# A change to a kernel

A Trainium2 kernel in raw Bass. Each change is traced through the code before it is run; then its result is given, and at the end why.

## The inputs

From the reference program:

~~~python
kernel_name = 'mk_seq_preln_d1_jaxref_r2_0b256b'
~~~

The reference program's inputs, by name, type and shape:

~~~text
L0_attn_x: float32 [8, 2048, 512]
L0_attn_A_log: float32 [512, 16]
L0_attn_D: float32 [512]
L0_attn_x_proj_w: float32 [96, 512]
L0_attn_dt_proj_w: float32 [512, 64]
L0_attn_dt_proj_b: float32 [512]
L0_ffn_weight_q: int8 [512, 512]
L0_ffn_weight_scale: float32 [512]
L0_ffn_bias: float32 [512]
~~~

## The kernel

This version passes the check below. Parts that the changes do not touch are left out, as marked.

~~~python
import concourse.bass as bass
from concourse import mybir
# ... lines 3 to 63 stand in the diff
    bf16 = mybir.dt.bfloat16
    int32 = mybir.dt.int32
    int64 = mybir.dt.int64
    ALU = mybir.AluOpType
    ACT = mybir.ActivationFunctionType
    B, LB, D, NS = x.shape[0], 2048, 512, 16
    L = 512
    T = L // 128
# ... lines 72 to 84 stand in the diff
    ctx = ExitStack()
    with ctx:
        def sb(name, shape, dt=fp32):
            return ctx.enter_context(nc.sbuf_tensor(name, shape, dt))
        def ps(name, shape, dt=fp32):
            return ctx.enter_context(nc.psum_tensor(name, shape, dt))
        def sem(name):
            return ctx.enter_context(nc.semaphore(name))
        X = [sb(f"X{i}", [128, T, D]) for i in range(NX)]
        XN = [sb(f"XN{i}", [128, T, D]) for i in range(2)]
        DEL = [sb(f"DEL{i}", [128, KB, L]) for i in range(2)]
        CB = sb("CB", [128, 4 * NG, L])
        XT = sb("XT", [128, KB, L])
        XP = sb("XP", [97, L])
# ... lines 99 to 115 stand in the diff
        wds = sb("wds", [97, D])
        al = sb("al", [128, KB, NS])
        ae = sb("ae", [128, KB, NS])
        an = sb("an", [128, KB, NS])
        dd = sb("dd", [128, KB, 128])
# ... lines 121 to 126 stand in the diff
        PQ = ps("PQ", [128, 512])
# ... lines 128 to 134 stand in the diff
        s_zd = sem("s_zd")
        s_ae = sem("s_ae")
        s_an = sem("s_an")
        s_wb = sem("s_wb")
# ... lines 139 to 148 stand in the diff
        s_exp = sem("s_exp")
# ... lines 150 to 158 stand in the diff
        s_xp = sem("s_xp")
        s_xpe = sem("s_xpe")
        s_bct = sem("s_bct")
        s_bce = sem("s_bce")
        s_dt = sem("s_dt")
        s_del = sem("s_del")
# ... lines 165 to 178 stand in the diff
        block = ctx.enter_context(nc.Block())
        def bank(p, i):
# ... lines 181 to 199 stand in the diff
        def _(sp):
            def load(p):
                i = p % NX
                if p >= NX:
                    sp.wait_ge(s_ax[(p - NX) % 2], 16 * ((p - NX) // 2 + 1))
                    sp.wait_ge(s_c, T * (p - NX + 1))
                sp.dma_start(X[i][:, :, :], xf[p * L:(p + 1) * L, :].rearrange("(t p) d -> p t d", p=128))\
                  .then_inc(s_xl[i], 16)
# ... lines 208 to 210 left out
            def store_c(p):
# ... lines 212 to 215 left out
                sp.dma_start(cs[p % 2], XP[80:96, :]).then_inc(s_cs, 16)
            def load_c(p, q):
                sp.wait_ge(s_cs, 16 * (p + 1))
                i = 4 * p + q
                if i >= NG:
                    sp.wait_ge(s_mul, 4 * (i - NG) + 4)
                sp.dma_start(CB[:, 4 * (i % NG):4 * (i % NG) + 4, :],
                             cs[p % 2, 4 * q:4 * q + 4, :].partition_broadcast(128)).then_inc(s_cb[i % NG], 16)
            def store_g(p):
                sp.wait_ge(s_bce, p + 1)
# ... lines 226 to 250 stand in the diff
            sp.dma_start(al[:, :, :], a_log.rearrange("(k p) n -> p k n", p=128)).then_inc(s_w, 16)
            sp.dma_start(dks[:, :], d_skip).then_inc(s_w, 16)
# ... lines 253 to 260 stand in the diff
            sp.dma_start(wsb[:, :], ws.partition_broadcast(128)).then_inc(s_w2, 16)
# ... lines 262 to 311 stand in the diff
                    gp.wait_ge(s_scan, 4 * (s + 1))
# ... lines 313 to 344 stand in the diff
            act.wait_ge(s_w, 80)
            act.activation(ae[:, :, :], al[:, :, :], ACT.Exp).then_inc(s_ae, 1)
            def decay(k, i):
                n, g = divmod(i, KB)
                s = NS * k + n
                if n == 0:
                    act.wait_ge(s_del, KB * k + g + 1)
                    if k == 0:
                        act.wait_ge(s_an, 1)
                if g == 0 and s >= NA:
# ... lines 355 to 366 stand in the diff
                        act.wait_ge(s_tb, 4 * scaled_unit(m - ND) + 4)
# ... lines 368 to 380 stand in the diff
                if g == 0 and p >= 1:
                    act.wait_ge(s_dy, T * p)
                act.activation(XT[:, g, :], bank(p, g)[:, :], ACT.Copy).then_inc(s_xe, 1)
            def xp_out(p):
                act.wait_ge(s_xp, p + 1)
                if p >= 1:
                    act.wait_ge(s_dt, KB * p)
                    act.wait_ge(s_cs, 16 * p)
                act.activation(XP[0:96, :], PM[0:96, :], ACT.Copy).then_inc(s_xpe, 1)
            def bc_out(p):
                act.wait_ge(s_bct, p + 1)
                if p >= 2:
                    act.wait_ge(s_dgs, 16 * NDG * (p - 1))
                act.activation(BC[p % 2][:, :, :], PM[:, :].rearrange("p (t e) -> p t e", t=T)[:, :, 64:80],
                               ACT.Copy).then_inc(s_bce, 1)
            def delta(p, g):
                act.wait_ge(s_dt, KB * p + g + 1)
                if g == 0 and p >= 2:
# ... lines 399 to 410 stand in the diff
                if j == 0 and p >= 1:
# ... lines 412 to 430 stand in the diff
                if u >= 2:
                    pe.wait_ge(s_scan, u - 1)
# ... lines 433 to 439 stand in the diff
                i.then_inc(s_tb, 1)
            def th(k, i):
# ... lines 442 to 448 stand in the diff
                    else:
                        pe.wait_ge(s_dd, KB)
                    for g in range(KB):
                        i = pe.matmul(Y[j][:, g * 128:(g + 1) * 128], XT[:, g, j * 128:(j + 1) * 128], dd[:, g, :],
                                      start=(g == 0), stop=False, skip_group_check=True)
                    i.then_inc(s_dy, 1)
                for g in range(KB):
                    i = pe.matmul(Y[j][:, g * 128:(g + 1) * 128], A[s % NA][:, g, j * 128:(j + 1) * 128], idf[:, :],
                                  is_transpose=True, start=False, stop=(n == NS - 1), skip_group_check=True)
                i.then_inc(s_th, 1)
            def x_t(p, g):
                if g == 0:
                    pe.wait_ge(s_xn, T * (p + 1))
                    if p >= 1:
                        pe.wait_ge(s_du, T * p)
                elif p:
                    pe.wait_ge(s_xe, KB * p + g)
                for j in range(T):
                    i = pe.transpose(bank(p, g)[:, j * 128:(j + 1) * 128], XN[p % 2][:, j, g * 128:(g + 1) * 128],
# ... lines 468 to 477 stand in the diff
            def b_c(p):
                pe.wait_ge(s_xpe, p + 1)
                for j in range(T):
                    i = pe.transpose(PM[:, j * 128:j * 128 + 96], XP[0:96, j * 128:(j + 1) * 128], idf[0:96, 0:96])
# ... lines 482 to 490 stand in the diff
                  .then_inc(s_dt, 1)
            def dl_t(p, j):
                if j == 0:
                    pe.wait_ge(s_del, KB * (p + 1))
                elif p:
                    pe.wait_ge(s_du, T * p + j)
                for g in range(KB):
                    i = pe.transpose(bank(p, j)[:, g * 128:(g + 1) * 128], DEL[p % 2][:, g, j * 128:(j + 1) * 128],
                                     idf[:, :])
# ... lines 500 to 519 stand in the diff
                    i = pe.matmul(bank_q(p, j)[:, :], QT[:, j, g, :], wqb[:, g, :], start=(g == 0), stop=(g == KB - 1))
                i.then_inc(s_mm, 1)
            run(x_t=x_t, x_p=x_p, d_t=d_t, b_c=lambda p, i: b_c(p), dl_t=dl_t, q_t=q_t, q_mm=q_mm, tb=tb, th=th)
        @block.vector
        def _(dve):
            def weights(p):
                if p:
                    return
                dve.wait_ge(s_w2, 64)
                for h, stage in enumerate((C, DB[2])):
                    low = stage[:, :, :].rearrange("p t d -> p (t d)").bitcast(int32)\
                        .rearrange("p (k o two) -> p k o two", k=2, two=2)[:, :, :, 0]
                    dve.tensor_copy(wqb[:, 2 * h:2 * h + 2, :], low).then_inc(s_wb, 1)
            def scan(k, i):
# ... lines 534 to 536 left out
                dve.wait_ge(s_tb, 4 * s + g + 1)
                init = 0.0
                if k % CPB:
                    if g == 0:
                        dve.wait_ge(s_car, car_done(s - NS))
                    init = CAR[:, n, g:g + 1]
                dve.tensor_tensor_scan(A[s % NA][:, g, :], A[s % NA][:, g, :], PB[(4 * s + g) % 2][:, :], init,
# ... lines 544 to 587 stand in the diff
    import numpy as _np
    import concourse.bacc as _bacc
    from concourse import mybir as _mybir
# ... lines 591 to 595 left out
    for name, a in zip(_INS, host):
        a = _np.ascontiguousarray(a)
        if a.dtype.kind in "iu":
            a = a.astype(_np.int64)
        arrays[f"in_{name}"] = a
# ... lines 601 to 607 stand in the diff
~~~

## The check

Each version is built for the chip and then run in the instruction-level simulator with its race detector on. The run must end, and the outputs must be finite and agree with the reference within bounds. A version can fail by a data race, a semaphore race, a deadlock, NaN or inf, wrong values, a read of memory that it has not written, or a refusal by the build. The simulator fills memory that was never written with NaN and refuses most reads of bytes that still belong to an earlier tile.

## Change 1, to the kernel above

~~~diff
--- before.py
+++ after.py
@@ -3,61 +3,117 @@
 from contextlib import ExitStack
 PERIOD = 1000
 PLACES = {
-        "act_b": (-28, -18, -12, -8, 17, 28, 30, 35, 37, 38, 40, 47, 104, 109, 116, 131, 148, 149, 189, 191,
-        220, 268, 300, 314, 338, 353, 363, 382, 385, 387, 408, 427, 438, 473, 560, 601, 622, 625, 634, 654,
-        658, 666, 669, 672, 714, 719, 746, 763, 766, 792, 863, 921),
-        "add_c": (2111,),
-        "add_x": (1592,),
-        "amax": (1358, 1423, 1458, 1504),
-        "ascale": (1580,),
-        "b_c": (-449,),
-        "bc_out": (-467,),
-        "carry": (75, 217, 288, 341, 416, 500, 516, 584, 604, 674, 696, 744, 833, 841, 977, 1058),
-        "centre": (1405, 1411, 1461, 1535),
-        "d_t": (-399, -349, -296, -284),
-        "decay": (-61, -53, -50, 10, 31, 32, 33, 36, 37, 53, 62, 86, 86, 102, 104, 106, 111, 113, 117, 132,
-        153, 179, 185, 249, 250, 251, 253, 363, 372, 381, 382, 413, 447, 452, 457, 470, 470, 484, 495, 510,
-        514, 519, 528, 530, 581, 582, 597, 620, 626, 684, 696, 710, 716, 720, 726, 727, 730, 736, 741, 758,
-        772, 854, 892, 922),
-        "delta": (-373, -336, -329, -319),
-        "dl_t": (-270, -236, -186, -169),
-        "du": (-290, -241, -229, -218),
-        "gather": (1068, 1131, 1168, 1171),
-        "load": (-3287,),
-        "load_c": (-941, -936, -810, -775),
-        "load_g": (-1166,),
-        "magic": (1569, 1633, 1645, 1680),
-        "put_bias": (-946,),
-        "q_mm": (1846, 1896, 2056, 2070),
-        "q_t": (1605, 1722, 1752, 1801),
-        "qt_out": (1668, 1682, 1697, 1734),
-        "rstd0": (-1295,),
-        "rstd1": (1393,),
-        "scale_out": (1821, 1924, 1994, 2035),
-        "scales": (1507,),
-        "scan": (-44, -27, -26, -15, 29, 46, 50, 51, 68, 105, 106, 119, 122, 123, 135, 163, 169, 178, 242,
-        248, 270, 270, 270, 317, 329, 329, 345, 364, 382, 400, 423, 479, 497, 504, 507, 509, 513, 539, 539,
-        548, 561, 565, 565, 566, 577, 608, 673, 679, 729, 768, 769, 769, 780, 797, 800, 831, 840, 844, 845,
-        845, 845, 846, 848, 851),
-        "stats0": (-1669, -1513, -1434, -1402),
-        "stats1": (1185, 1187, 1199, 1223),
-        "store_c": (-1902,),
-        "store_g": (-1233,),
-        "tb": (-11, 4, 32, 38, 65, 72, 72, 90, 91, 95, 100, 103, 104, 104, 106, 133, 179, 179, 237, 291, 319,
-        332, 351, 354, 361, 366, 374, 405, 422, 426, 427, 440, 475, 517, 548, 561, 568, 572, 579, 597, 605,
-        623, 628, 667, 696, 696, 704, 716, 743, 762, 782, 809, 815, 832, 837, 848, 863, 871, 892, 893, 895,
-        896, 897, 955),
-        "th": (172, 181, 200, 207, 235, 256, 272, 324, 333, 351, 359, 366, 367, 387, 401, 421, 452, 458, 466,
-        481, 498, 521, 545, 562, 564, 569, 576, 579, 613, 635, 668, 672, 689, 697, 712, 717, 775, 796, 796,
-        802, 817, 819, 855, 871, 890, 892, 893, 894, 908, 990, 993, 1014, 1037, 1068, 1070, 1079, 1080, 1088,
-        1090, 1091, 1094, 1095, 1097, 1121),
-        "times_c": (128, 238, 339, 359, 416, 503, 574, 600, 634, 679, 736, 766, 891, 942, 1053, 1067),
-        "weights": (-1320,),
-        "x_p": (-644, -603, -575, -568),
-        "x_t": (-812, -694, -675, -659),
-        "xn": (-899, -890, -874, -835),
-        "xp_out": (-510,),
-        "xt_out": (-751, -747, -746, -707),
+        "act_b": (-99, -85, -58, -28, -26, -17, -17, 16, 36, 51, 69, 85, 141, 169, 176, 179, 205, 254, 256,
+        287, 292, 326, 328, 352, 358, 365, 379, 407, 472, 498, 516, 519, 580, 597, 633, 649, 689, 692, 710,
+        738, 791, 793, 821, 852),
+        "add_c": (2096,),
+        "add_x": (1123,),
+        "aggr0": (-1133,),
+        "amax": (1488,),
+        "ascale": (1265,),
+        "b_c": (-467,),
+        "bc_out": (-461,),
+        "carry": (56, 129, 192, 240, 288, 326, 366, 438, 546, 603, 682, 765, 796, 840, 922, 985),
+        "centre": (1485, 1494, 1505, 1520),
+        "d_t": (-422, -344, -316, -303),
+        "decay": (-129, -102, -69, -51, -22, -9, 22, 28, 34, 82, 85, 107, 133, 135, 141, 141, 144, 149, 160,
+        185, 200, 203, 208, 219, 226, 278, 283, 295, 319, 324, 342, 360, 377, 405, 417, 435, 477, 483, 534,
+        535, 541, 542, 543, 560, 561, 564, 566, 567, 716, 729, 752, 756, 756, 777, 783, 791, 795, 799, 799,
+        799, 806, 811, 818, 846),
+        "delta": (-423, -364, -318, -306),
+        "dl_t": (-278, -123, -114, -82),
+        "du": (-130, -120, -87, -56),
+        "eps0": (-1155,),
+        "gather": (1097, 1110, 1201, 1216),
+        "last_c": (-547,),
+        "last_q": (-2102, -2088, -2059, -2041),
+        "load": (-2805,),
+        "load_c": (-776, -718, -701, -693),
+        "load_g": (-902, -754, -725, -668, -574),
+        "put_bias": (-1952,),
+        "q_mm": (1959, 2057, 2082, 2106),
+        "q_t": (1784, 1816, 1879, 1918),
+        "qt_out": (1793, 1842, 1897, 1959),
+        "rstd0": (-1387,),
+        "scale_a": (2032, 2080, 2099, 2138),
+        "scale_out": (2310, 2420, 2571, 2712),
+        "scale_p": (1792, 1814, 1879, 1934),
+        "scales": (1570,),
+        "scan": (-6, 5, 10, 34, 34, 35, 54, 77, 100, 101, 114, 143, 154, 204, 209, 211, 237, 271, 293, 303,
+        332, 342, 350, 352, 359, 370, 371, 372, 378, 402, 422, 462, 543, 552, 554, 595, 597, 604, 623, 627,
+        636, 639, 639, 645, 646, 651, 685, 708, 723, 739, 740, 746, 746, 804, 857, 857, 873, 875, 909, 914,
+        941, 962, 967, 974),
+        "square": (1363, 1368, 1381, 1392),
+        "stats0": (-1917, -1621, -1357, -1333),
+        "step": (1344,),
+        "store_c": (-912,),
+        "store_g": (-1406,),
+        "tb": (-34, 7, 12, 19, 29, 51, 57, 67, 92, 97, 106, 130, 142, 172, 182, 201, 217, 223, 255, 266, 284,
+        294, 316, 328, 333, 352, 373, 377, 405, 431, 446, 469, 481, 522, 527, 529, 533, 543, 561, 592, 630,
+        632, 647, 670, 671, 694, 706, 709, 720, 731, 742, 771, 780, 786, 807, 814, 817, 851, 878, 888, 900,
+        924, 926, 947),
+        "th": (148, 185, 213, 240, 257, 264, 270, 289, 323, 343, 363, 369, 373, 411, 434, 450, 457, 472, 488,
+        505, 523, 528, 534, 536, 547, 556, 597, 618, 631, 637, 641, 650, 711, 716, 733, 740, 758, 764, 778,
+        785, 792, 809, 812, 838, 838, 865, 890, 900, 925, 933, 943, 1001, 1005, 1010, 1014, 1015, 1021, 1034,
+        1036, 1057, 1087, 1095, 1126, 1140),
+        "times_c": (-253, 72, 101, 127, 151, 152, 250, 310, 345, 514, 521, 537, 549, 614, 616, 630),
+        "var1": (1462,),
+        "weights": (-1366,),
+        "x_p": (-620, -578, -525, -479),
+        "x_t": (-864, -693, -669, -656),
+        "xn": (-949, -892, -874, -872),
+        "xp_out": (-509,),
+        "xt_out": (-758, -700, -675, -671),
+}
+FIRST = {
+        "act_b": (-679, -675, -643, -544, -540, -503, -475, -371, -341, -318, -193, -138),
+        "aggr0": (-5500,),
+        "b_c": (-3091,),
+        "bc_out": (-2061,),
+        "carry": (-253, 152),
+        "d_t": (-4057, -3794, -3682, -3363),
+        "decay": (-719, -480, -456, -432, -429, -380, -334, -225, -223, -208, -100, 32),
+        "delta": (-2880, -2862, -2825, -2797),
+        "dl_t": (-3081, -2918, -2822, -2709),
+        "du": (-3875, -3331, -3112, -3078),
+        "eps0": (-6513,),
+        "load": (-7237,),
+        "load_c": (-2222, -1463, -1309, -1273),
+        "load_g": (-2300, -1939, -1845, -1812, -1674),
+        "rstd0": (-8094,),
+        "scan": (-667, -618, -290, -285, -154, -38, 60, 85),
+        "stats0": (-5936, -5619, -5592, -5557),
+        "store_c": (-4347,),
+        "store_g": (-3613,),
+        "tb": (-2344, -2137, -2113, -2019, -1985, -1883, -1694, -1535),
+        "th": (143, 197, 203, 251),
+        "times_c": (-124, -82),
+        "x_p": (-7054, -6870, -6690, -5935),
+        "x_t": (-7743, -7243, -7118, -6722),
+        "xn": (-6091, -5950, -5859, -5396),
+        "xp_out": (-3014,),
+        "xt_out": (-5386, -4953, -4868, -4454),
+}
+LAST = {
+        "add_c": (6138,),
+        "add_x": (1980,),
+        "amax": (3967,),
+        "ascale": (3144,),
+        "centre": (2804, 3018, 4986, 5418),
+        "gather": (2572, 2995, 3162, 3324),
+        "last_c": (2219,),
+        "last_q": (5290, 5819, 5914, 6228),
+        "put_bias": (-179,),
+        "q_mm": (3288, 4113, 4210, 4391),
+        "q_t": (1829, 2140, 3268, 3990),
+        "qt_out": (5660, 5667, 5831, 6081),
+        "scale_a": (2736, 3339, 3514, 4186),
+        "scale_out": (6935, 7006, 7310, 7500),
+        "scale_p": (3070, 3880, 4173, 4915),
+        "scales": (4294,),
+        "square": (1309, 1443, 1597, 1759),
+        "step": (4625,),
+        "var1": (2394,),
 }
 def build(nc, cs, dg, x, a_log, d_skip, wxp, wdt, dt_b, wq, ws, bias, out):
     fp32 = mybir.dt.float32
@@ -72,13 +128,15 @@
     KB = D // 128
     NCH = B * LB // L
     CPB = LB // L
+    END = NCH - 1
     MAGIC = 12582912.0
     NX = 4
-    DIAG = (3, 8, 13)
+    DIAG = (2, 5, 8, 11, 14)
     SCALED = tuple(n for n in range(NS) if n not in DIAG)
+    NV = 0
     NB, NDG = len(SCALED), len(DIAG)
     W = NDG * T * 128
-    NA, ND, NG = 6, 3, 2
+    NA, ND, NG, NR = 7, 3, 2, 4
     xf = x.rearrange("b l d -> (b l) d")
     of = out.rearrange("b l d -> (b l) d")
     AX = mybir.AxisListType
@@ -99,17 +157,19 @@
         BC = [sb(f"BC{i}", [128, T, NS]) for i in range(2)]
         A = [sb(f"A{i}", [128, KB, L]) for i in range(NA)]
         DB = [sb(f"DB{i}", [128, T, D]) for i in range(ND)]
-        DG = [sb(f"DG{i}", [128, NDG, T, 128]) for i in range(2)]
+        DG = sb("DG", [128, NR, T, 128])
         CAR = sb("CAR", [128, NS, KB])
         C = sb("C", [128, T, D])
         QT = sb("QT", [128, T, KB, 128], bf16)
-        ST = [sb(f"ST{i}", [128, T, 6]) for i in range(2)]
-        MV = [sb(f"MV{i}", [128, T, 2]) for i in range(2)]
-        SM = [sb(f"SM{i}", [128, 4, T]) for i in range(2)]
-        AM = sb("AM", [128, 3, T])
+        ST = sb("ST", [128, T, 6])
+        MV = sb("MV", [128, T, 2])
+        SX = sb("SX", [128, 3, T])
+        SM = sb("SM", [128, 4, T])
+        PW = sb("PW", [128, 2, T])
+        RO = sb("RO", [128, 2, T])
+        AM = sb("AM", [128, 4, T])
         ones = sb("ones", [128, 128])
-        mhalf = sb("mhalf", [128, T])
-        magic_c = sb("magic_c", [128, 1])
+        halves = sb("halves", [128, 2, T])
         idf = sb("idf", [128, 128])
         wqb = sb("wqb", [128, KB, D], bf16)
         wxs = sb("wxs", [128, KB, 96])
@@ -121,6 +181,8 @@
         dks = sb("dks", [128, KB])
         wsb = sb("wsb", [128, D])
         bib = sb("bib", [128, D])
+        one = sb("one", [1, 128], bf16)
+        big = sb("big", [1, D], bf16)
         PB = [ps(f"PB{i}", [128, L]) for i in range(2)]
         Y = [ps(f"Y{i}", [128, D]) for i in range(T)]
         PM = ps("PM", [128, 512])
@@ -128,7 +190,7 @@
         s_w = sem("s_w")
         s_w2 = sem("s_w2")
         s_xl = [sem(f"s_xl{i}") for i in range(NX)]
-        s_cst = sem("s_cst")
+        s_x0 = [sem(f"s_x0{j}") for j in range(T)]
         s_id = sem("s_id")
         s_one = sem("s_one")
         s_zero = sem("s_zero")
@@ -139,10 +201,11 @@
         s_db = sem("s_db")
         s_car = sem("s_car")
         s_mul = sem("s_mul")
+        s_mg = sem("s_mg")
         s_cs = sem("s_cs")
         s_cb = [sem(f"s_cb{i}") for i in range(NG)]
         s_dgs = sem("s_dgs")
-        s_dgl = [sem(f"s_dgl{i}") for i in range(2)]
+        s_dgl = [sem(f"s_dgl{i}") for i in range(NR)]
         s_dd = sem("s_dd")
         s_dy = sem("s_dy")
         s_y = sem("s_y")
@@ -150,9 +213,12 @@
         s_tb = sem("s_tb")
         s_th = sem("s_th")
         s_scan = sem("s_scan")
-        s_bn = [sem(f"s_bn{i}") for i in range(2)]
-        s_ag = [sem(f"s_ag{i}") for i in range(2)]
-        s_rs = [sem(f"s_rs{i}") for i in range(2)]
+        s_bn = sem("s_bn")
+        s_ag = sem("s_ag")
+        s_nm = sem("s_nm")
+        s_sq = sem("s_sq")
+        s_rs = sem("s_rs")
+        s_st = sem("s_st")
         s_xn = sem("s_xn")
         s_xt = sem("s_xt")
         s_xe = sem("s_xe")
@@ -165,14 +231,22 @@
         s_dlt = sem("s_dlt")
         s_du = sem("s_du")
         s_c = sem("s_c")
+        s_cl = sem("s_cl")
         s_am = sem("s_am")
         s_as = sem("s_as")
+        s_pw = sem("s_pw")
         s_k = sem("s_k")
-        s_t = sem("s_t")
+        s_pv = sem("s_pv")
+        s_z = sem("s_z")
+        s_zm = sem("s_zm")
+        s_ep = sem("s_ep")
+        s_big = sem("s_big")
         s_qt = sem("s_qt")
         s_qe = sem("s_qe")
         s_mm = sem("s_mm")
         s_o = sem("s_o")
+        s_oa = sem("s_oa")
+        s_op = sem("s_op")
         s_bi = [sem(f"s_bi{i}") for i in range(2)]
         s_ax = [sem(f"s_ax{i}") for i in range(2)]
         s_ac = [sem(f"s_ac{i}") for i in range(2)]
@@ -181,19 +255,28 @@
             return PM if p else Y[i]
         def bank_q(p, j):
             return PQ if p < NCH - 1 else Y[j]
+        def place(name, i, p):
+            if p == 0 and i < len(FIRST.get(name, ())):
+                return FIRST[name][i]
+            if p == END and name in LAST:
+                return PERIOD * p + LAST[name][i]
+            return PERIOD * p + PLACES[name][i]
         def run(**tasks):
-            every = sorted((t % PERIOD, t // PERIOD, name, i) for name in tasks for i, t in enumerate(PLACES[name]))
-            late = [x[1] for x in every]
-            for k in range(min(late), NCH + max(late)):
-                for _, n, name, i in every:
-                    if 0 <= k - n < NCH:
-                        tasks[name](k - n, i)
+            for _, name, i, p in sorted((place(name, i, p), name, i, p) for name in tasks
+                                        for i in range(len(PLACES[name])) for p in range(NCH)):
+                tasks[name](p, i)
         def car_done(s):
             full, k = divmod(s + 1, NS)
             return (full - full // CPB) * NS + (k if full % CPB != CPB - 1 else 0)
         def scaled(s):
             full, k = divmod(s + 1, NS)
             return full * NB + len([n for n in SCALED if n < k])
+        def loaded(p):
+            return 16 * (p // NX + (1 if p % NX else 0))
+        def rows(p):
+            return XN[(p + 1) % 2] if p == END else C
+        def diag_unit(e):
+            return NS * (e // NDG) + DIAG[e % NDG]
         def scaled_unit(m):
             return NS * (m // NB) + SCALED[m % NB]
         @block.sync
@@ -226,25 +309,28 @@
                 if p == 0:
                     sp.wait_ge(s_zd, 32)
                 if p >= 2:
-                    sp.wait_ge(s_dgl[p % 2], 16 * (p // 2))
+                    for e in range(NDG * (p - 2), NDG * (p - 1)):
+                        sp.wait_ge(s_dgl[e % NR], 16 * (e // NR + 1))
                 diagonals = dg[p % 2, 0:128 * (W + 1)].rearrange("(p w) -> p w", w=W + 1)[:, 0:W]\
                     .rearrange("p (n j c) -> p n j c", n=NDG, c=128)
                 for d, n in enumerate(DIAG):
                     sp.dma_start(diagonals[:, d, :, 0], BC[p % 2][:, :, n], allow_slow_non_contiguous=True)\
                       .then_inc(s_dgs, 16)
-            def load_g(p):
+            def load_g(p, d):
+                e = NDG * p + d
                 sp.wait_ge(s_dgs, 16 * NDG * (p + 1))
-                if p >= 2:
-                    sp.wait_ge(s_tb, 4 * NS * (p - 1))
-                sp.dma_start(DG[p % 2][:, :, :, :],
-                             dg[p % 2, 0:128 * W].rearrange("(p n j c) -> p n j c", p=128, n=NDG, c=128))\
-                  .then_inc(s_dgl[p % 2], 16)
+                if e >= NR:
+                    sp.wait_ge(s_tb, 4 * diag_unit(e - NR) + 4)
+                sp.dma_start(DG[:, e % NR, :, :],
+                             dg[p % 2, 0:128 * W].rearrange("(p n j c) -> p n j c", p=128, n=NDG, c=128)[:, d, :, :])\
+                  .then_inc(s_dgl[e % NR], 16)
             def put_bias(p):
                 if p == 0:
                     sp.wait_ge(s_w2, 64)
                 sp.dma_start(of[p * L:(p + 1) * L, :].rearrange("(t p) d -> p t d", p=128),
                              bib[:, :].unsqueeze(1).broadcast_to([128, T, D])).then_inc(s_bi[p % 2], 16)
-            load(0)
+            for j in range(T):
+                sp.dma_start(X[0][:, j, :], xf[j * 128:(j + 1) * 128, :]).then_inc(s_x0[j], 16)
             sp.dma_start(wxs[:, :, :], wxp.rearrange("(k p) e -> p k e", p=128)).then_inc(s_w, 16)
             sp.dma_start(wds[0:64, :], wdt).then_inc(s_w, 16)
             sp.dma_start(wds[96:97, :], dt_b).then_inc(s_w, 16)
@@ -253,8 +339,9 @@
             load(1)
             sp.wait_ge(s_zero, 1)
             for i in range(2):
-                sp.dma_start(dg[i, 0:128 * W].rearrange("(p w) -> p w", p=128),
-                             DG[0][:, :, :, :].rearrange("p n j c -> p (n j c)")).then_inc(s_zd, 16)
+                sp.dma_start(dg[i, 0:128 * W].rearrange("(p n w) -> p n w", p=128, n=NDG),
+                             DG[:, 0, :, :].rearrange("p j c -> p (j c)").unsqueeze(1).broadcast_to([128, NDG, T * 128]))\
+                  .then_inc(s_zd, 16)
             for h, stage in enumerate((C, DB[2])):
                 sp.dma_start(stage[:, :, :].rearrange("p t d -> p (t d)").bitcast(int64).rearrange("p (k o) -> p k o", k=2),
                              wq[256 * h:256 * h + 256, :].rearrange("(k p) o -> p k o", p=128)).then_inc(s_w2, 16)
@@ -262,50 +349,77 @@
             sp.dma_start(bib[:, :], bias.partition_broadcast(128)).then_inc(s_w2, 16)
             load(2)
             run(load=lambda p, i: later(p), store_c=lambda p, i: store_c(p), load_c=load_c,
-                store_g=lambda p, i: store_g(p), load_g=lambda p, i: load_g(p), put_bias=lambda p, i: put_bias(p))
+                store_g=lambda p, i: store_g(p), load_g=load_g, put_bias=lambda p, i: put_bias(p))
             for i in range(2):
                 sp.wait_ge(s_bi[i], 16 * (NCH // 2))
                 sp.wait_ge(s_ax[i], 16 * (NCH // 2))
-                sp.wait_ge(s_ac[i], 16 * (NCH // 2))
+                sp.wait_ge(s_ac[i], 16 * (NCH // 2) + (16 * (T - 1) if i == END % 2 else 0))
             sp.wait_ge(s_cs, 16 * NCH)
         @block.gpsimd
         def _(gp):
             gp.memset(ones[:, :], 1.0).then_inc(s_one, 1)
-            gp.memset(mhalf[:, :], -0.5).then_inc(s_one, 1)
-            gp.memset(magic_c[:, :], MAGIC).then_inc(s_one, 1)
+            gp.memset(halves[:, 0, :], -0.5).then_inc(s_one, 1)
+            gp.memset(halves[:, 1, :], 0.5).then_inc(s_one, 1)
             gp.wait_ge(s_one, 3)
             gp.memset(XP[96:97, :], 1.0).then_inc(s_one, 1)
             gp.wait_ge(s_one, 4)
             gp.memset(wds[64:96, :], 0.0).then_inc(s_one, 1)
             gp.wait_ge(s_one, 5)
-            gp.memset(DG[0][:, :, :, :], 0.0).then_inc(s_zero, 1)
+            gp.memset(DG[:, 0, :, :], 0.0).then_inc(s_zero, 1)
+            gp.memset(one[:, :], 1.0).then_inc(s_big, 1)
+            gp.memset(big[:, :], MAGIC).then_inc(s_big, 1)
             gp.wait_ge(s_one, 1)
             gp.affine_select(out=idf[:, :], in_=ones[:, :], compare_op=ALU.is_equal, fill=0.0,
                              base=0, pattern=[[-1, 128]], channel_multiplier=1).then_inc(s_id, 1)
-            gp.wait_ge(s_ae, 1)
-            gp.tensor_scalar(an[:, :, :], ae[:, :, :], -1.0, 1.0, ALU.mult, ALU.mult).then_inc(s_an, 1)
-            gp.wait_ge(s_id, 1)
-            gp.wait_ge(s_w, 80)
-            for g in range(KB):
-                gp.tensor_scalar(dd[:, g, :], idf[:, :], dks[:, g:g + 1], 1.0, ALU.mult, ALU.mult).then_inc(s_dd, 1)
-            def rstd(p, w):
-                m, sm, c0 = MV[w], SM[w], 4 * p
-                gp.wait_ge(s_ag[w], T * (p + 1))
+            def rstd0(p):
+                gp.wait_ge(s_ep, 2 * p + 2)
                 if p >= 1:
-                    gp.wait_ge(s_c if w else s_xn, T * p)
-                gp.tensor_scalar(sm[:, 0, :], m[:, :, 1], 1e-5, 1.0, ALU.add, ALU.mult).then_inc(s_rs[w], 1)
-                gp.tensor_scalar(sm[:, 1, :], m[:, :, 0], -1.0, 1.0, ALU.mult, ALU.mult).then_inc(s_rs[w], 1)
-                gp.wait_ge(s_rs[w], c0 + 2)
-                gp.tensor_tensor(sm[:, 2, :], sm[:, 0, :], mhalf[:, :], ALU.pow).then_inc(s_rs[w], 1)
-                gp.wait_ge(s_rs[w], c0 + 3)
-                gp.tensor_tensor(sm[:, 3, :], sm[:, 2, :], sm[:, 1, :], ALU.mult).then_inc(s_rs[w], 1)
-            def carry(k, n):
-                s = NS * k + n
-                if k % CPB != CPB - 1:
-                    gp.wait_ge(s_scan, 4 * (s + 1))
-                    gp.tensor_copy(CAR[:, n, :], A[s % NA][:, :, L - 1]).then_inc(s_car, 1)
+                    gp.wait_ge(s_xn, T * p)
+                gp.tensor_tensor(SM[:, 2, :], SM[:, 0, :], halves[:, 0, :], ALU.pow).then_inc(s_rs, 1)
+                gp.wait_ge(s_rs, 2 * p + 1)
+                gp.tensor_tensor(SM[:, 3, :], SM[:, 2, :], SM[:, 1, :], ALU.mult).then_inc(s_rs, 1)
+                if p == 0:
+                    skip()
+            def skip():
+                gp.wait_ge(s_ae, 1)
+                gp.tensor_scalar(an[:, :, :], ae[:, :, :], -1.0, 1.0, ALU.mult, ALU.mult).then_inc(s_an, 1)
+                gp.wait_ge(s_id, 1)
+                gp.wait_ge(s_w, 80)
+                for g in range(KB):
+                    gp.tensor_scalar(dd[:, g, :], idf[:, :], dks[:, g:g + 1], 1.0, ALU.mult, ALU.mult).then_inc(s_dd, 1)
+            def ascale(p):
+                if p >= 1:
+                    gp.wait_ge(s_st, p)
+                gp.wait_ge(s_pv, p + 1)
+                if p == END:
+                    gp.tensor_tensor(RO[:, 0, :], PW[:, 0, :], halves[:, 0, :], ALU.pow).then_inc(s_pw, 1)
+                    gp.wait_ge(s_am, p + T)
+                    gp.tensor_tensor(RO[:, 1, :], PW[:, 1, :], halves[:, 1, :], ALU.pow).then_inc(s_as, 1)
+                    gp.wait_ge(s_pw, 1)
+                else:
+                    gp.wait_ge(s_am, p + 1)
+                    gp.tensor_tensor(RO[:, :, :], PW[:, :, :], halves[:, :, :], ALU.pow).then_inc(s_as, 1)
+                gp.wait_ge(s_as, p + 1)
+                gp.tensor_tensor(AM[:, 0, :], RO[:, 0, :], RO[:, 1, :], ALU.mult).then_inc(s_z, 1)
+                gp.wait_ge(s_z, p + 1)
+                if p >= 1:
+                    gp.wait_ge(s_o, NV * p)
+                    gp.wait_ge(s_oa, (T - NV) * p)
+                gp.tensor_scalar(AM[:, 1, :], AM[:, 0, :], 1e-6 * D, 1.0 / (127.0 * D), ALU.max, ALU.mult).then_inc(s_zm, 1)
+            def step(p):
+                if p == END:
+                    gp.wait_ge(s_st, p)
+                gp.wait_ge(s_k, p + 1)
+                gp.tensor_tensor(AM[:, 3, :], AM[:, 2, :], RO[:, 0, :], ALU.mult).then_inc(s_st, 1)
             def times_c(k, n):
                 s = NS * k + n
+                if s == NS * NCH - 1:
+                    gp.wait_ge(s_cb[s // 4 % NG], 16 * (s // 4 // NG + 1))
+                    for g in range(KB - 1):
+                        gp.wait_ge(s_scan, 4 * s + g + 1)
+                        gp.tensor_tensor(A[s % NA][:, g, :], A[s % NA][:, g, :], CB[:, s % (4 * NG), :],
+                                         ALU.mult).then_inc(s_mg, 1)
+                    return
                 if k % CPB != CPB - 1:
                     gp.wait_ge(s_car, car_done(s))
                 else:
@@ -313,32 +427,41 @@
                 gp.wait_ge(s_cb[s // 4 % NG], 16 * (s // 4 // NG + 1))
                 gp.tensor_tensor(A[s % NA][:, :, :], A[s % NA][:, :, :],
                                  CB[:, s % (4 * NG), :].unsqueeze(1).broadcast_to([128, KB, L]), ALU.mult).then_inc(s_mul, 1)
-            def ascale(p):
-                gp.wait_ge(s_am, T * (p + 1))
-                if p >= 1:
-                    gp.wait_ge(s_o, T * p)
-                gp.tensor_scalar(AM[:, 1, :], AM[:, 0, :], 1e-6, 1.0 / 127.0, ALU.max, ALU.mult).then_inc(s_as, 1)
             def centre(p, j):
+                if p == END:
+                    return
                 if j == 0:
-                    gp.wait_ge(s_rs[1], 4 * p + 4)
-                    gp.wait_ge(s_wb, 2)
-                    if p >= 1:
-                        gp.wait_ge(s_ac[(p - 1) % 2], 16 * ((p - 1) // 2 + 1))
-                gp.tensor_scalar(C[:, j, :], X[p % NX][:, j, :], SM[1][:, 2, j:j + 1], SM[1][:, 3, j:j + 1],
-                                 ALU.mult, ALU.add).then_inc(s_c, 1)
+                    gp.wait_ge(s_st, p + 1)
+                    gp.wait_ge(s_nm, p + 1)
+                gp.tensor_scalar(C[:, j, :], X[p % NX][:, j, :], SX[:, 1, j:j + 1], AM[:, 3, j:j + 1],
+                                 ALU.add, ALU.mult).then_inc(s_c, 1)
+            def scale_p(p, i):
+                j = NV + i
+                if p == END:
+                    return
+                gp.wait_ge(s_oa, (T - NV) * p + i + 1)
+                gp.wait_ge(s_w2, 64)
+                gp.tensor_tensor(C[:, j, :], C[:, j, :], wsb[:, :], ALU.mult).then_inc(s_op, 1)
             def add_x(p):
                 gp.wait_ge(s_y, T * (p + 1))
                 gp.wait_ge(s_bi[p % 2], 16 * (p // 2 + 1))
                 gp.dma_start(of[p * L:(p + 1) * L, :].rearrange("(t p) d -> p t d", p=128), X[p % NX][:, :, :],
                              accum_op=ALU.add).then_inc(s_ax[p % 2], 16)
             def add_c(p):
-                gp.wait_ge(s_o, T * (p + 1))
+                if p == END:
+                    gp.wait_ge(s_ax[p % 2], 16 * (p // 2 + 1))
+                    for j in range(T):
+                        gp.wait_ge(s_o, NV * p + j + 1)
+                        gp.dma_start(of[p * L + j * 128:p * L + (j + 1) * 128, :], rows(p)[:, j, :], accum_op=ALU.add)\
+                          .then_inc(s_ac[p % 2], 16)
+                    return
+                gp.wait_ge(s_o, NV * (p + 1))
+                gp.wait_ge(s_op, (T - NV) * (p + 1))
                 gp.wait_ge(s_ax[p % 2], 16 * (p // 2 + 1))
                 gp.dma_start(of[p * L:(p + 1) * L, :].rearrange("(t p) d -> p t d", p=128), C[:, :, :],
                              accum_op=ALU.add).then_inc(s_ac[p % 2], 16)
-            run(rstd0=lambda p, i: rstd(p, 0), rstd1=lambda p, i: rstd(p, 1), centre=centre, carry=carry, times_c=times_c,
-                ascale=lambda p, i: ascale(p), add_x=lambda p, i: add_x(p),
-                add_c=lambda p, i: add_c(p))
+            run(rstd0=lambda p, i: rstd0(p), ascale=lambda p, i: ascale(p), step=lambda p, i: step(p), centre=centre,
+                times_c=times_c, scale_p=scale_p, add_x=lambda p, i: add_x(p), add_c=lambda p, i: add_c(p))
         @block.scalar
         def _(act):
             act.preload_act_table_set("natural_log_exp_and_others")
@@ -355,12 +478,20 @@
                     act.wait_ge(s_th, 4 * (s - NA + 1))
                 act.activation(A[s % NA][:, g, :], DEL[k % 2][:, g, :], ACT.Exp, scale=an[:, g, n:n + 1])\
                    .then_inc(s_exp, 1)
+            def carry(k, n):
+                s = NS * k + n
+                if k % CPB != CPB - 1:
+                    act.wait_ge(s_scan, 4 * (s + 1))
+                    act.activation(CAR[:, n, :], A[s % NA][:, :, L - 1], ACT.Copy).then_inc(s_car, 1)
             def act_b(k, i):
                 m, j = divmod(i, T)
                 n = SCALED[m]
                 m += NB * k
+                if i == 0:
+                    act.wait_ge(s_bce, k + 1)
+                if i < T:
+                    act.wait_ge(s_du, T * k + j + 1)
                 if j == 0:
-                    act.wait_ge(s_du, T * (k + 1))
                     if m == 2:
                         act.wait_ge(s_wb, 2)
                     if m >= ND:
@@ -368,13 +499,37 @@
                 i = act.activation(DB[m % ND][:, j, :], XN[k % 2][:, j, :], ACT.Copy, scale=BC[k % 2][:, j, n:n + 1])
                 if j == T - 1:
                     i.then_inc(s_db, 1)
+            def eps0(p):
+                act.wait_ge(s_ag, T * (p + 1))
+                if p >= 1:
+                    act.wait_ge(s_rs, 2 * p)
+                act.activation(SM[:, 0, :], MV[:, :, 1], ACT.Copy, bias=1e-5).then_inc(s_ep, 1)
+                act.activation(SM[:, 1, :], MV[:, :, 0], ACT.Copy, scale=-1.0).then_inc(s_ep, 1)
+            def square(p, j):
+                act.wait_ge(s_y, T * p + j + 1)
+                if j == 0:
+                    act.wait_ge(s_wb, 2)
+                    if p == END:
+                        act.wait_ge(s_tb, 4 * NS * p)
+                    elif p >= 1:
+                        act.wait_ge(s_ac[(p - 1) % 2], 16 * ((p - 1) // 2 + 1))
+                        act.wait_ge(s_pv, p)
+                act.activation(rows(p)[:, j, :], X[p % NX][:, j, :], ACT.Square, bias=SX[:, 0, j:j + 1], scale=-float(D),
+                               accum_out=SX[:, 2, j:j + 1]).then_inc(s_sq, 1)
+            def var1(p):
+                act.wait_ge(s_sq, T * (p + 1))
+                if p >= 1:
+                    act.wait_ge(s_as, p)
+                    act.wait_ge(s_c, T * p)
+                act.activation(PW[:, 0, :], SX[:, 2, :], ACT.Copy, bias=1e-5, scale=1.0 / D ** 3).then_inc(s_pv, 1)
+                act.activation(SX[:, 1, :], SX[:, 0, :], ACT.Copy, scale=-1.0 / D).then_inc(s_nm, 1)
             def xn(p, j):
                 if j == 0:
-                    act.wait_ge(s_rs[0], 4 * p + 4)
+                    act.wait_ge(s_rs, 2 * p + 2)
                     if p >= 2:
                         act.wait_ge(s_tb, 4 * NS * (p - 1))
-                act.activation(XN[p % 2][:, j, :], X[p % NX][:, j, :], ACT.Identity, bias=SM[0][:, 3, j:j + 1],
-                               scale=SM[0][:, 2, j:j + 1]).then_inc(s_xn, 1)
+                act.activation(XN[p % 2][:, j, :], X[p % NX][:, j, :], ACT.Identity, bias=SM[:, 3, j:j + 1],
+                               scale=SM[:, 2, j:j + 1]).then_inc(s_xn, 1)
             def xt_out(p, g):
                 n = KB * p + g
                 act.wait_ge(s_xt, n + 1)
@@ -399,12 +554,13 @@
                     act.wait_ge(s_exp, 4 * NS * (p - 1))
                     act.wait_ge(s_dlt, T * (p - 1))
                 act.activation(DEL[p % 2][:, g, :], bank(p, g)[:, :], ACT.Softplus).then_inc(s_del, 1)
-            def magic(p, j):
+            def scale_a(p, i):
+                j = NV + i
+                if p == END:
+                    return
+                act.wait_ge(s_mm, T * p + j + 1)
                 act.wait_ge(s_k, p + 1)
-                if p == 0:
-                    act.wait_ge(s_one, 5)
-                act.activation(C[:, j, :], C[:, j, :], ACT.Identity, bias=magic_c[:, 0:1],
-                               scale=AM[:, 2, j:j + 1]).then_inc(s_t, 1)
+                act.activation(C[:, j, :], bank_q(p, j)[:, :], ACT.Copy, scale=AM[:, 1, j:j + 1]).then_inc(s_oa, 1)
             def qt_out(p, j):
                 n = T * p + j
                 act.wait_ge(s_qt, n + 1)
@@ -412,19 +568,24 @@
                     act.wait_ge(s_mm, T * p)
                 act.activation(QT[:, j, :, :].rearrange("p k l -> p (k l)"), bank_q(p, j)[:, :], ACT.Copy,
                                bias=-MAGIC).then_inc(s_qe, 1)
-            run(xn=xn, xt_out=xt_out, delta=delta,
+            run(xn=xn, square=square, eps0=lambda p, i: eps0(p), var1=lambda p, i: var1(p),
+                xt_out=xt_out, delta=delta,
                 xp_out=lambda p, i: xp_out(p), bc_out=lambda p, i: bc_out(p),
-                magic=magic, qt_out=qt_out, decay=decay, act_b=act_b)
+                qt_out=qt_out, scale_a=scale_a, decay=decay, act_b=act_b,
+                carry=carry)
         @block.tensor
         def _(pe):
             pe.wait_ge(s_id, 1)
+            for i in range(60):
+                pe.transpose(PQ[:, 0:128], idf[:, :], idf[:, :])
             def tb(k, i):
                 n, g = divmod(i, KB)
                 s = NS * k + n
                 if g == 0:
                     if n in DIAG:
                         pe.wait_ge(s_du, T * (k + 1))
-                        pe.wait_ge(s_dgl[k % 2], 16 * (k // 2 + 1))
+                        e = NDG * k + DIAG.index(n)
+                        pe.wait_ge(s_dgl[e % NR], 16 * (e // NR + 1))
                     else:
                         pe.wait_ge(s_db, scaled(s))
                 u = 4 * s + g
@@ -433,7 +594,7 @@
                 for j in range(T):
                     if n in DIAG:
                         i = pe.matmul(PB[u % 2][:, j * 128:(j + 1) * 128], XN[k % 2][:, j, g * 128:(g + 1) * 128],
-                                      DG[k % 2][:, DIAG.index(n), j, :], start=True, stop=True)
+                                      DG[:, (NDG * k + DIAG.index(n)) % NR, j, :], start=True, stop=True)
                     else:
                         i = pe.transpose(PB[u % 2][:, j * 128:(j + 1) * 128],
                                          DB[(scaled(s) - 1) % ND][:, j, g * 128:(g + 1) * 128], idf[:, :])
@@ -442,7 +603,10 @@
                 n, j = divmod(i, T)
                 s = NS * k + n
                 if j == 0:
-                    pe.wait_ge(s_mul, s + 1)
+                    if s == NS * NCH - 1:
+                        pe.wait_ge(s_mg, KB)
+                    else:
+                        pe.wait_ge(s_mul, s + 1)
                 if n == 0:
                     if k >= 1:
                         pe.wait_ge(s_y, T * (k - 1) + j + 1)
@@ -468,10 +632,11 @@
                                      idf[:, :])
                 i.then_inc(s_xt, 1)
             def x_p(p, g):
-                if g == 0:
+                if p == 0:
+                    pe.wait_ge(s_xe, g + 1)
+                    pe.wait_ge(s_w, 80)
+                elif g == 0:
                     pe.wait_ge(s_xe, KB * (p + 1))
-                    if p == 0:
-                        pe.wait_ge(s_w, 80)
                 i = pe.matmul(PM[0:96, :], wxs[:, g, :], XT[:, g, :], start=(g == 0), stop=(g == KB - 1))
                 if g == KB - 1:
                     i.then_inc(s_xp, 1)
@@ -482,9 +647,11 @@
                 i.then_inc(s_bct, 1)
             def d_t(p, g):
                 if g == 0:
-                    pe.wait_ge(s_bce, p + 1)
                     if p == 0:
+                        pe.wait_ge(s_xpe, 1)
                         pe.wait_ge(s_one, 5)
+                    else:
+                        pe.wait_ge(s_bce, p + 1)
                 elif p:
                     pe.wait_ge(s_del, KB * p + g)
                 pe.matmul(bank(p, g)[:, :], wds[:, g * 128:(g + 1) * 128], XP[:, :], start=True, stop=True)\
@@ -500,20 +667,31 @@
                 i.then_inc(s_dlt, 1)
             def q_t(p, j):
                 n = T * p + j
-                pe.wait_ge(s_t, n + 1)
+                if p == END:
+                    pe.wait_ge(s_cl, j + 1)
+                else:
+                    pe.wait_ge(s_c, n + 1)
+                if n == 0:
+                    pe.wait_ge(s_big, 2)
                 if j == 0 and p >= 1:
-                    pe.wait_ge(s_o, T * p)
+                    pe.wait_ge(s_oa, (T - NV) * p)
                 elif j >= 1 and p < NCH - 1:
                     pe.wait_ge(s_qe, n)
+                pe.matmul(bank_q(p, j)[:, :], one[:, :], big[:, :], start=True, stop=False, skip_group_check=True)
                 for g in range(KB):
-                    i = pe.transpose(bank_q(p, j)[:, g * 128:(g + 1) * 128], C[:, j, g * 128:(g + 1) * 128], idf[:, :])
+                    i = pe.matmul(bank_q(p, j)[:, g * 128:(g + 1) * 128], rows(p)[:, j, g * 128:(g + 1) * 128], idf[:, :],
+                                  is_transpose=True, start=False, stop=(g == KB - 1), skip_group_check=True)
                 i.then_inc(s_qt, 1)
             def q_mm(p, j):
                 n = T * p + j
-                if j == 0:
+                if p == END:
+                    pe.wait_ge(s_qe, n + 1)
+                elif j == 0:
                     pe.wait_ge(s_qe, T * (p + 1))
-                elif p < NCH - 1:
-                    pe.wait_ge(s_o, n)
+                elif j <= NV:
+                    pe.wait_ge(s_o, NV * p + j)
+                else:
+                    pe.wait_ge(s_oa, (T - NV) * p + j - NV)
                 if n == 0:
                     pe.wait_ge(s_wb, 2)
                 for g in range(KB):
@@ -544,44 +722,67 @@
                                        ALU.mult, ALU.add).then_inc(s_scan, 1)
             def gather(p, j):
                 dve.wait_ge(s_th, 4 * NS * (p + 1) - 3 + j)
-                dve.tensor_tensor(X[p % NX][:, j, :], Y[j][:, :], X[p % NX][:, j, :], ALU.add).then_inc(s_y, 1)
-            def stats(p, w, j):
+                if j == 0 and p >= 1:
+                    dve.wait_ge(s_sq, T * p)
+                    dve.wait_ge(s_nm, p)
+                dve.scalar_tensor_tensor(X[p % NX][:, j, :], Y[j][:, :], 1.0, X[p % NX][:, j, :], ALU.mult, ALU.add,
+                                         accum_out=SX[:, 0, j:j + 1]).then_inc(s_y, 1)
+            def stats(p, j):
                 n = T * p + j
-                if w == 1:
-                    dve.wait_ge(s_y, n + 1)
+                if p == 0:
+                    dve.wait_ge(s_x0[j], 16)
                 elif j == 0:
-                    dve.wait_ge(s_xl[p % NX], 16 * (p // NX + 1))
-                if j == 0 and p >= 1:
-                    dve.wait_ge(s_ag[w], T * p)
-                dve.bn_stats(ST[w][:, j, :], X[p % NX][:, j, :]).then_inc(s_bn[w], 1)
-                if j == T - 1:
-                    dve.wait_ge(s_bn[w], n + 1)
-                    if p >= 1:
-                        dve.wait_ge(s_rs[w], 4 * p)
-                    for i in range(T):
-                        dve.bn_aggr(MV[w][:, i, :], ST[w][:, i, :]).then_inc(s_ag[w], 1)
+                    dve.wait_ge(s_xl[p % NX], loaded(p))
+                    dve.wait_ge(s_ag, T * p)
+                dve.bn_stats(ST[:, j, :], X[p % NX][:, j, :]).then_inc(s_bn, 1)
+            def aggr(p):
+                dve.wait_ge(s_bn, T * (p + 1))
+                if p >= 1:
+                    dve.wait_ge(s_ep, 2 * p)
+                for i in range(T):
+                    dve.bn_aggr(MV[:, i, :], ST[:, i, :]).then_inc(s_ag, 1)
             def du(p, j):
                 n = T * p + j
                 dve.wait_ge(s_dlt, n + 1)
                 dve.tensor_tensor(XN[p % 2][:, j, :], bank(p, j)[:, :], XN[p % 2][:, j, :], ALU.mult).then_inc(s_du, 1)
-            def amax(p, j):
-                dve.wait_ge(s_c, T * p + j + 1)
-                if j == 0 and p >= 1:
+            def amax(p):
+                if p >= 1:
                     dve.wait_ge(s_as, p)
-                dve.tensor_reduce(AM[:, 0, j:j + 1], C[:, j, :], AX.X, ALU.max, apply_absolute_value=True)\
-                   .then_inc(s_am, 1)
+                if p == END:
+                    for j in range(T):
+                        dve.wait_ge(s_sq, T * p + j + 1)
+                        dve.tensor_reduce(PW[:, 1, j:j + 1], rows(p)[:, j, :], AX.X, ALU.max).then_inc(s_am, 1)
+                else:
+                    dve.wait_ge(s_sq, T * (p + 1))
+                    dve.tensor_reduce(PW[:, 1, :], C[:, :, :], AX.X, ALU.max).then_inc(s_am, 1)
             def scales(p):
-                dve.wait_ge(s_as, p + 1)
+                dve.wait_ge(s_zm, p + 1)
                 if p >= 1:
-                    dve.wait_ge(s_t, T * p)
+                    dve.wait_ge(s_st, p)
                 dve.reciprocal(AM[:, 2, :], AM[:, 1, :]).then_inc(s_k, 1)
+            def last_c(p):
+                if p == END:
+                    s = NS * NCH - 1
+                    dve.wait_ge(s_scan, 4 * s + 4)
+                    dve.wait_ge(s_cb[s // 4 % NG], 16 * (s // 4 // NG + 1))
+                    dve.tensor_tensor(A[s % NA][:, KB - 1, :], A[s % NA][:, KB - 1, :], CB[:, s % (4 * NG), :],
+                                      ALU.mult).then_inc(s_mg, 1)
+            def last_q(p, j):
+                if p == END:
+                    dve.wait_ge(s_st, p + 1)
+                    dve.wait_ge(s_nm, p + 1)
+                    dve.tensor_scalar(rows(p)[:, j, :], X[p % NX][:, j, :], SX[:, 1, j:j + 1], AM[:, 3, j:j + 1],
+                                      ALU.add, ALU.mult).then_inc(s_cl, 1)
             def scale_out(p, j):
                 n = T * p + j
+                if j >= NV and p < END:
+                    return
                 dve.wait_ge(s_mm, n + 1)
-                dve.scalar_tensor_tensor(C[:, j, :], bank_q(p, j)[:, :], AM[:, 1, j:j + 1], wsb[:, :],
+                dve.scalar_tensor_tensor(rows(p)[:, j, :], bank_q(p, j)[:, :], AM[:, 1, j:j + 1], wsb[:, :],
                                          ALU.mult, ALU.mult).then_inc(s_o, 1)
-            run(stats0=lambda p, i: stats(p, 0, i), stats1=lambda p, i: stats(p, 1, i), gather=gather, du=du, amax=amax, scale_out=scale_out, scales=lambda p, i: scales(p), weights=lambda p, i: weights(p),
-                scan=scan)
+            run(stats0=stats, aggr0=lambda p, i: aggr(p), gather=gather, du=du, amax=lambda p, i: amax(p),
+                scale_out=scale_out, scales=lambda p, i: scales(p),
+                weights=lambda p, i: weights(p), last_c=lambda p, i: last_c(p), last_q=last_q, scan=scan)
 _INS = ["x", "a_log", "d_skip", "wxp", "wdt", "dt_b", "wq", "ws", "bias"]
 def kernel(L0_attn_x, L0_attn_A_log, L0_attn_D, L0_attn_x_proj_w, L0_attn_dt_proj_w, L0_attn_dt_proj_b,
            L0_ffn_weight_q, L0_ffn_weight_scale, L0_ffn_bias):
@@ -601,7 +802,7 @@
         args.append(nc.dram_tensor(f"in_{name}", a.shape, _mybir.dt.from_np(a.dtype), kind="ExternalInput").ap())
     o = nc.dram_tensor("out_0", (8, 2048, 512), _mybir.dt.float32, kind="ExternalOutput").ap()
     cs = nc.dram_tensor("c_rows", (2, 16, 512), _mybir.dt.float32).ap()
-    dg = nc.dram_tensor("b_diag", (2, 128 * 1537), _mybir.dt.float32).ap()
+    dg = nc.dram_tensor("b_diag", (2, 128 * 2561), _mybir.dt.float32).ap()
     build(nc, cs, dg, *args, o)
     r = _run(nc, [arrays], core_ids=[0])
     return r.results[0]["out_0"]
~~~

### Trace

1. Hunks in order.
- Tables: new `PLACES`, plus `FIRST` (chunk 0) and `LAST` (chunk END=31).
- Constants: `DIAG` has 5 entries, `NB`=11, `NV`=0, `NA`=7, `NR`=4.
- Buffers: `DG` becomes a ring of 4; `SX`, `PW`, `RO`, `halves`, `one`, `big` are added, and the second statistics set goes.
- Semaphores: `s_x0`, `s_mg`, `s_nm`, `s_sq`, `s_st`, `s_pv`, `s_z`, `s_zm`, `s_ep`, `s_big`, `s_oa`, `s_op`, `s_cl`, `s_pw`; `s_dgl` has four.
- `run` sorts all (task, chunk) pairs by time.
- Sync: ring loads, chunk 0 in four DMAs.
- Pool: `rstd0`, `ascale`, `step`, `centre`, `scale_p`, `add_c`; `carry` moves to Act.
- Act: `eps0`, `square`, `var1`, `scale_a`; `magic` goes.
- PE: 60 warm-up transposes, MAGIC by matmul into `bank_q`.
- DVE: `gather` with a sum, `amax` on squares, `last_c`, `last_q`, `scale_out` only at END.
- `dg` grows to 128*2561.

2. Space per partition, in KiB: X 32, XN 16, DEL 16, CB 16, XT 8, XP 2, A 56, DB 24, DG 8, C 8, QT 4, wqb 4, wds/dd/wsb/bib 8, wxs 1.5, ones and idf 1, BC 0.5, CAR 0.25, al/ae/an 0.75, one 0.25, big 1. That is 207.25 KiB = 212224 B. ST 96, MV 32, SX 48, SM 64, PW 32, RO 32, AM 64, halves 32, dks 16 add 416, giving 212640. The Trainium skill's SBUF page leaves about 208 KiB = 212992 B. It fits narrowly. PSUM stays at 2+4+1+1 = 8 banks.

3. Arithmetic. `gather` leaves S = sum(X) in SX0. `square` gives (S - 512x)^2 = D²(x-m)², with its sum in SX2. `scale=1.0 / D ** 3, bias=1e-5` gives var+eps. PW1 = D² max², and its power 0.5 is D·max. AM0 = rstd·D·max; `1e-6 * D` and `1.0 / (127.0 * D)` restore the old scale. AM3 = rstd/scale, and `centre` is (x - m)·AM3. Correct. MAGIC = 1.5·2^23 is exact in bf16; the K=1 matmul fills the bank with `start=True`, then `is_transpose` with `start=False` adds, the form `th` uses on `Y`. The fp32 add rounds to an integer and `qt_out` subtracts MAGIC.

4. Do the tables swap tasks at a FIRST/PLACES seam? th: 251 then 257. scan: 85 then 100. decay: 32 then 133. act_b: -138 then 141. carry: 152 then 192. times_c: -82 then 101. All keep their order.

5. Pool waits ahead of its producers: is there a cycle? `rstd0(k+1)` sits at -387, before `times_c(k-1,13)` at -386, and waits for `eps0` (-155) and `aggr0` (-133). DVE scans before that reach index 55, n=13 of chunk k-1. Its decay needs th of n=6, hence `times_c` 6 at 310-1000, already issued. Decay n=15 needs th n=8, hence `times_c` 8. No cycle. `times_c(k,0)` at -253 waits for `carry(k,0)` at 56, which needs scans n=0 and nothing later on Pool.

6. `scale_p(k-2,3)` at -66 blocks Pool until `scale_a` at 138. Act before that has `carry(k,1)` and decays to n=3, whose slots need th of chunk k-1, n=12. PE's `q_mm` at -41, 57, 82, 106 alternates with `scale_a` at 32, 80, 99, 138. `th(k,0)` follows at 148. Clear.

7. `ascale(k-1)` at 265 waits for var1 at 462 and amax at 488; `step` at 344 waits for scales at 570. DVE before 570 runs scans up to index 34 (n=8), with tb at 481 to 527. PE's th before 527 reaches n=5, needing `times_c` 5 (152). Decay n=8 needs th n=1. No cycle.

8. The `DG` ring: `sp.wait_ge(s_tb, 4 * diag_unit(e - NR) + 4)`. Chunk 0: e=4 waits for tb of n=2 and precedes `load_c(0,1)` (-1674 before -1463). tb of n=2 needs slot 0 and scans, and no `times_c`; CB group 0 came at -2222. It proceeds. In a middle chunk `load_c(p,3)` waits for `times_c(p,7)`, which needs diagonals n=2 and 5, loaded earlier as d=0 and 1. `load_g(p,3)`, for n=11, follows. It closes. `load_g` waits for 80·(p+1) on `s_dgs`, and `store_g(p+1)` comes after all of chunk p's loads. The zero copy reads slot 0; `store_g(0)` waits for `s_zd` 32, so `load_g(0,0)` is behind it.

9. X loads: chunk 0 uses `s_x0`, so `s_xl[0]` starts with chunk 4: `loaded(4)`=16, `loaded(5)`=32, `loaded(1)`=16. `load(p)` waits for `s_c` 4(p-3), at most 112, while centre supplies 124. `later` is left out; its old use is unchanged.

10. `d_t(0)` no longer waits for `s_bce`. Can `x_t(1,0)` overwrite PM before `bc_out(0)` reads it? Chunk 0's `d_t` writes `Y`. `x_t(1,0)` waits for `s_xn` 8; `xn(1)` stands on Act behind `act_b(0,0)`, which executes `act.wait_ge(s_bce, k + 1)`. Ordered. `x_p(0,g)` takes XT g after `s_xe` g+1, and PM is free.

11. Small buffers. SX0 is rewritten after `s_sq` 4p and `s_nm` p. SX1: `var1` waits for `s_c`. PW: `s_as` p for both writers. RO: `s_st`. AM1: `gp.wait_ge(s_oa, (T - NV) * p)`. AM2: scales waits for `s_st`. AM3 against centre(p-1): var1's `s_c` wait reaches Pool through `s_pv`. SM and MV: `s_rs`, `s_ep`, `s_xn`. `square` at END omits `s_pv`; but `times_c(31,15)` at 630 follows `ascale(30)`, which waited for `s_pv`, and reaches `s_y` through `s_mg` and th.

12. C: `square` waits for `s_wb` 2, then for `s_ac` of the preceding chunk. `centre` follows amax through `s_as` and `s_st`. `scale_a(j)` follows all of `q_t` through `s_mm`; `scale_p` waits for `s_oa`, and `add_c` for `s_op` 4(p+1). PQ: `q_t(p,0)` waits for `s_oa` 4p, `q_mm(j)` for `s_oa` 4p+j.

13. END: `rows(31)` = XN[0]. `square` waits for `s_tb` 4·16·31 = 1984, all of chunk 30's tb, hence its act_b. `s_mg` gets 3 from Pool and 1 from `last_c`; th waits for 4. `s_am` ends at 31+4 = 35, and `gp.wait_ge(s_am, p + T)` asks 35. `q_t` waits for `s_cl` j+1, after gather has read `Y`. `q_mm` waits for `s_qe` n+1 before overwriting `Y[j]`; PE order is q_t0, q_t1, q_t2, q_mm0, q_t3, so each has its producer earlier. `s_ac[1]` gets 15+4 = 19 increments of 16, and the wait asks 256+48 = 304. The four accumulating DMAs hit separate rows after `s_ax`.

14. Operands: Pool touches only SBUF; `Copy` has immediate biases, as `qt_out` has; `scalar_tensor_tensor` takes one PSUM tensor. `halves` is covered by `s_one` 3 on Pool, `one` and `big` by `s_big` 2. The Trainium skill's page on ScalarE activation tables gives ACTIVATE an accumulator output summed over the free dimension, as `square` needs; for the Vector instruction the builder's default for `accum_out` is not printed.

15. No fault was met. The riskiest new accesses are XN[0] reused at END, closed by `act.wait_ge(s_tb, 4 * NS * p)`, and the ring of four, closed by the `diag_unit` wait. The remaining doubts are the narrow room and unprinted builder behaviour. The forecast is a pass.

Verdict before the run: it passes the check (chance of passing: 83 in 100).

### Result

The version passed the check. It also gave the right result on a Trainium2 chip.

## Why change 1 passed

A near version failed with a data race:

~~~text
RaceCondition: Single-core race (core 0)
READ(BC0) without proper synchronization with prior op WRITE(BC0) which is Activation instruction #17, but this READ is only synchronized with Activation instructions through #16.
Prior Instruction I-4445 : ACT Activation wait:S[s_bct]>=1 out=[dt.float32@BC0_set:[[64, 128], [1, 64]]] in=[dt.float32@PM_set+64:[[512, 128], [128, 4], [1, 16]], 0, 1, 0] func=ActivationFunctionType.Copy  update:S[s_bce]++1
Current Instruction I-4450 : ACT Activation wait:S[s_du]>=1 out=[dt.float32@DB0_set:[[2048, 128], [1, 512]]] in=[dt.float32@XN0_set:[[2048, 128], [1, 512]], 0, dt.float32@BC0_set:[[64, 128], [1, 1]], 0] func=ActivationFunctionType.Copy 
~~~

From that version to this one:

~~~diff
--- before.py
+++ after.py
@@ -488,4 +488,6 @@
                 n = SCALED[m]
                 m += NB * k
+                if i == 0:
+                    act.wait_ge(s_bce, k + 1)
                 if i < T:
                     act.wait_ge(s_du, T * k + j + 1)
~~~

The easiest place to break was the read of `BC` in chunk 0. `act_b` passes `BC[k % 2][:, j, n:n + 1]` as its `scale`, and `bc_out` writes it on the same Act queue. The old `d_t` waited for `s_bce` in every chunk, so `s_du`, reached through `s_dt`, `s_del` and `s_dlt`, also proved that `BC` was written. The change makes chunk 0's `d_t` wait for `s_xpe` instead, and `FIRST` puts `bc_out(0)` (-2061) behind the four `delta` (-2880 to -2797) on Act, so `s_du` no longer proves it.

The message fits this exactly. Act instructions before `bc_out(0)` are `ae` 1, `eps0` 2, `xn` 4, `xt_out` 4, `xp_out` 1 and `delta` 4: sixteen, so `bc_out(0)` is #17. In the near version `act_b` waits for `s_du>=1`, whose chain ends at the fourth `delta`, #16. The checker therefore reports I-4450 reading `BC0` unordered after I-4445.

The line that differs, `act.wait_ge(s_bce, k + 1)` at `i == 0`, restores the order for every later `act_b` of the chunk. The rule, from the message, is that queue order alone does not order a write and a later read on the Act engine. Chunks from 1 on keep `pe.wait_ge(s_bce, p + 1)` in `d_t`. The `DG` ring, the chunk 31 path and the Pool waits also held.

The trace in hindsight. The forecast was right. Step 10 came closest: it saw that chunk 0's `d_t` drops `s_bce` and quoted the line that matters. It used that line only to order `PM` against `x_t(1,0)`. The read of `BC` by `act_b`, the pair the near version raced on, is not examined in any step, so the pass was reasoned only in part.

Step 5 is false at "`times_c` 6 at 310-1000": entry 6 is 250, so its place is -750, and 310 belongs to entry 7. It is still issued before -387, so the finding stands.

The pass settles two doubts of step 15: the narrow room and the builder's handling of `accum_out`. Step 9 left `later` unread, as its lines are left out.

To carry over. When a wait is moved to an earlier event to start one consumer sooner, list each other reader that relied on the old wait through a chain, same-engine scalar operands included, and check that each is still ordered after the writer, by its own wait or through another one.
